# A change to a kernel

A Trainium2 kernel in raw Bass. Each change is traced through the code before it is run; then its result is given, and at the end why.

## The inputs

The reference program's inputs, by name, type and shape:

~~~text
L0_attn_x: float32 [8, 512, 128]
L0_attn_Wq: float32 [128, 128]
L0_attn_bq: float32 [128]
L0_attn_Wk: float32 [128, 8]
L0_attn_bk: float32 [8]
L0_attn_Wv: float32 [128, 8]
L0_attn_bv: float32 [8]
L0_attn_Wo: float32 [128, 128]
L0_attn_bo: float32 [128]
L0_ffn_Wqkv: float32 [6, 128, 3072]
L0_ffn_q_scale: float32 [6, 64]
L0_ffn_k_scale: float32 [6, 64]
L0_ffn_Wo: float32 [6, 1024, 128]
L0_ffn_ln_g: float32 [6, 128]
L0_ffn_ln_b: float32 [6, 128]
L0_ffn_W1: float32 [6, 128, 682]
L0_ffn_b1: float32 [6, 682]
L0_ffn_W2: float32 [6, 341, 128]
L0_ffn_b2: float32 [6, 128]
~~~

## The kernel

This version passes the check below. Parts that the changes do not touch are left out, as marked.

~~~python
from contextlib import ExitStack
import numpy as np
import concourse.bass as bass
from concourse.bass import OrderedEngineSet
from concourse import mybir
from concourse.alu_op_type import AluOpType as ALU
ACT = mybir.ActivationFunctionType
AX = mybir.AxisListType
F32 = mybir.dt.float32
F32R = mybir.dt.float32r
BF16 = mybir.dt.bfloat16
I32 = mybir.dt.int32
P = 128
B, S, D = 8, 512, 128
TILES = S // P
MQA_H, MQA_D = 16, 8
DEPTH, H, DH = 6, 16, 64
INNER = H * DH
WINDOW = 32
FF = int(D * 4 * 2 / 3)
FC = -(-FF // P)
FR = FF - (FC - 1) * P
BIAS_ROW = 96
QK_SCALE = 8.0
# ... lines 25 to 29 left out
    def __init__(self, semaphore, per, ahead=1):
        self.sem, self.per, self.credit = semaphore, per, per * ahead
    def at(self, k, cycle):
        return cycle * self.per + (self.credit + k)
def rotary_tables():
    half = np.arange(0, DH, 2, dtype=np.float32)
# ... lines 36 to 40 left out
    scale = np.power(base[None, :].astype(np.float64), power[:, None].astype(np.float64))
    cos, sin = np.cos(freqs.astype(np.float64)), np.sin(freqs.astype(np.float64))
    both = lambda a, b: np.concatenate([a, b], -1)
    q_scale, k_scale = QK_SCALE / ROOT_SCALE, 1.0 / ROOT_SCALE
# ... lines 45 to 49 left out
PER_GROUP = MQA_H // GROUPS
HEADS = B * MQA_H
QKV_W = D + 2 * MQA_D
SCORE_SCALE = float(np.float32(1.0) / np.sqrt(np.float32(MQA_D)))
# ... lines 54 to 56 left out
PROB_AT = {0: 0, 1: 512, 3: 896, 2: 1024}
PROB_BANKS = ((0,), (1, 3), (2,))
# ... lines 59 to 64 stand in the diff
def steps():
    for n in range(FIRST_STEP, LAST_STEP):
        yield n, n // MQA_H, n % MQA_H
def batch_of(b):
    return 0 <= b < B
def fills(m):
# ... lines 71 to 77 stand in the diff
        def bank(name):
            return ctx.enter_context(nc.psum_tensor(name, [P, 512], F32))
        def sem(name):
            return semaphore("a_" + name)
        x_tok, xT = c["x_tok"], c["xT"]
# ... lines 83 to 97 left out
        kT = [sb(f"a_kT{p}", [P, PER_GROUP, S], F32R) for p in range(2)]
# ... lines 99 to 102 left out
        attn, attnT = sb("a_attnb", [P, TILES, D]), sb("a_attnTb", [P, S])
        o, y = sb("a_ob", [P, TILES, D]), sb("a_yb", [P, TILES, D])
        score = [bank("a_score0"), bank("a_score1")]
# ... lines 106 to 111 stand in the diff
        stats_done = [sem(f"stats{k}") for k in range(3)]
        var_done = [sem(f"var{k}") for k in range(3)]
        rstd_done = [sem(f"rstd{k}") for k in range(3)]
        xn_done, xnT_full, xnT_done = sem("xn"), sem("xnT_full"), sem("xnT")
        qkv_full, hi_done, lo_done, again_done = sem("qkv_full"), sem("hi"), sem("lo"), sem("again")
# ... lines 117 to 125 left out
        o_done, x2_done, y_done, yT_full, yT_done = sem("o"), sem("x2"), sem("y"), sem("yT_full"), sem("yT")
        block = ctx.enter_context(nc.Block())
        @block.sync
        def _(sp):
# ... lines 130 to 143 left out
            sp.dma_start(wo[:, :], weights["Wo"]).then_inc(wo_loaded, 16)
            for e in credits:
                sp.sem_inc(e.sem, e.credit)
            sp.wait_ge(zeroed, 2)
            sp.wait_ge(selected, 8)
            for n in range(1, P // WINDOW):
# ... lines 150 to 160 stand in the diff
        def _(pool):
            pool.wait_ge(zeroed, 1)
# ... lines 163 to 224 left out
            def negated_maxima(group):
# ... lines 226 to 229 left out
                nc.gpsimd.tensor_scalar(qa[b % 2][:, :, heads, 24], row_max[:, :, heads], -1.0, None,
                                        ALU.mult).then_inc(m_hi, 1)
# ... lines 232 to 240 stand in the diff
                if n == FIRST_STEP:
# ... lines 242 to 431 left out
        def _(act):
            def copy(out, in_):
                return nc.scalar.activation(out, in_, ACT.Copy)
# ... lines 435 to 489 left out
            def between(n, b, h):
# ... lines 491 to 506 left out
                if batch_of(old):
                    if h == 8:
                        attn_turned(old)
                    elif h == 12:
# ... lines 511 to 522 stand in the diff
            nc.vector.memset(c["ident_bf"][:, :], 0.0)
# ... lines 524 to 531 left out
            nc.vector.memset(c["ones"][:, :], 1.0).then_inc(zeroed, 1)
            dve.wait_ge(zeroed, 1)
            nc.vector.memset(minus_row[0:1, :], 0.0).then_inc(no_rows, 1)
            nc.vector.tensor_copy(ones_r[:, :], c["ones"][:, :])
            def other_constants():
                nc.vector.memset(c["mean_of"][:, :], 1.0 / D)
                nc.vector.memset(c["guess_bias"][:, :], GUESS_BIAS)
# ... lines 539 to 548 stand in the diff
                    last.then_inc(stats_done[norm], 1)
# ... lines 550 to 595 left out
            def lo_parts(b, u):
# ... lines 597 to 599 left out
                qkv = near[:, 0:2 * QKV_W].rearrange("p (t n) -> p t n", t=2)
# ... lines 601 to 620 left out
            def weighted(group):
# ... lines 622 to 625 left out
                if g == 0:
                    at_least(dve, oT_full, b)
                width = PER_GROUP * MQA_D
                nc.vector.tensor_tensor(
# ... lines 630 to 635 stand in the diff
                    split_biases()
                    other_constants()
                    dve.wait_ge(padded, 1)
# ... lines 639 to 667 left out
                if h % PER_GROUP == 3 and 0 <= group < B * GROUPS:
# ... lines 669 to 680 stand in the diff
HS = PER * P
STEPS = B * HALVES
LEAD = 2
G_COL, B_COL = 2 * FC, 2 * FC + 1
# ... lines 685 to 687 left out
ROOT_SCALE = 16.0
LAST_COPIED = (("q_T", "k_T"), ("q_T", "k_T"))
LAG = 2
# ... lines 691 to 700 left out
NEXT_WEIGHTS = {
    "Act": {(-2, "aQq:3"): "hi_q0", (-2, "MK:1"): "hi_k0", (-2, "bQk:3"): "hi_k1", (-2, "GEL"): "hi_q1",
# ... lines 703 to 709 stand in the diff
    "PE": "Tq:30 Y:0 mean:13 Y:1 X:28 Tk:30 V:28 S:30 var:13 X:29 spread:13 Y:2 V:29 Tq:31 W:29 Tk:31 GG:13 "
    "AA:13 S:31 X:30 F4:13 V:30 Y:3 mean:14 var:14 X:31 Y:4 spread:14 V:31 GG:14 AA:14 Y:5 Y:6 W:31 F4:14 "
# ... lines 712 to 727 left out
def tokens(engine):
    for token in CYCLE[engine].split():
        name, _, t = token.partition(":")
        yield token, name, int(t) if t else 0
def slots():
    found, at = {}, 0
# ... lines 734 to 739 left out
SLOT = slots()
def in_cycle(name, t):
    return next(at for _, n, at in tokens("PE") if n == name and (at - t) % PER == 0)
# ... lines 743 to 749 stand in the diff
        tile = None if at is None else (PER * at + t if name not in FFN else PER * (at - LAG))
        if end is None and at is not None and at >= STEPS - HALVES:
            pieces = NEXT_WEIGHTS.get(engine, {}).get((at - STEPS, token), "").split()
            steps += [((piece,), None, "", 1) for piece in pieces]
        if tile is not None and (tile < begin or (end is not None and tile >= end)):
# ... lines 755 to 768 stand in the diff
    at = STEPS - 1
    for token in LAST[engine].split():
        name, _, n = token.partition(":")
# ... lines 772 to 774 left out
        same = [(t, x) for x, kind, t in tokens(engine) if kind == name and (name in FFN or (int(n) - t) % PER == 0)]
        t, steady = same[0]
        at = int(n) + LAG if name in FFN else (int(n) - t) // PER
        yield at, (name,), t, steady
def layer_events(sem):
# ... lines 780 to 782 left out
    return {
# ... lines 784 to 787 left out
        **each("masked", "s_full", "row_max", "shifted", "exp", "denom", "recip", "weights", "pT_full", "pT", "pv_full", "oT"),
        **once("w_full", "x_mid", "xf", "mean_full", "centred", "f_square", "var_full", "f_var", "f_rstd", "spread_full", "xn", "xn_hi",
# ... lines 790 to 822 stand in the diff
        def banks(name):
# ... lines 824 to 839 stand in the diff
        newton, exp_table = sb("newton_b", [P, 2 * H]), sb("exp_table", [P, 1])
        by_cos, by_sin = sb("by_cos", [P, 2, 2, INNER]), sb("by_sin", [P, 2, INNER])
        qT = sb("qTb", [P, 2, PAIRS, P])
        kT = sb("kTb", [P, PAIRS, HS])
# ... lines 844 to 849 left out
        weights, attnT = sb("weightsb", [P, PAIRS, 2, KEYS]), sb("attnT", [P, PAIRS, HS])
        xf, xc, fsq = sb("xfb", [P, HS + 1]), sb("xcb", [P, HS]), sb("fsqb", [P, HS])
        xn_hi, xn_lo = sb("xn_hib", [P, HS], F32R), sb("xn_lob", [P, HS], F32R)
        f_var, f_rstd = sb("f_varb", [P, PER]), sb("f_rstdb", [P, PER])
        hidden = sb("hidden", [P, FC, HS])
        proj, score = banks("proj"), banks("score")
# ... lines 856 to 867 stand in the diff
        normalised, summed, stored, x_loaded = sem("o_normalised"), sem("o_summed"), sem("o_stored"), sem("o_x_loaded")
        AT_ONCE = QKV // S
# ... lines 870 to 872 left out
        def wait_tile(eng, name, t, when, k=1):
            base, p = when
            eng.wait_ge(e[name].sem, e[name].at((t + PER * p) * (e[name].per // PER) + k, base))
        def wait_halves(eng, name, t, when):
            wait_tile(eng, name, t, when, 2)
        def heads_half(kind):
            half = "ab".index(kind[0])
            return half, slice(half * INNER // 2, (half + 1) * INNER // 2)
        def wait_half(eng, name, when, k=1):
            base, p = when
            eng.wait_ge(e[name].sem, e[name].at((p - LAG) * e[name].per + k, base))
        def wait_pair(eng, name, t, when, k=1):
            base, p = when
            eng.wait_ge(e[name].sem, e[name].at((p + t // PER) * e[name].per + k, base))
        def residual_of(u):
            b, first, n = UNITS[u]
# ... lines 889 to 895 stand in the diff
            return squares[:, u % 2 * S:u % 2 * S + UNITS[u][2] * P]
# ... lines 897 to 907 left out
        def run(eng, name, step, new_layer=lambda layer: None, last_layer=lambda: None):
# ... lines 909 to 918 left out
            one = OrderedEngineSet([eng.engine])
# ... lines 920 to 922 left out
            with nc.body(f"{name}_layer_loop", valid_engines=one):
                layer = nc.snap(registers, min_val=0, max_val=DEPTH - 2)
# ... lines 925 to 938 left out
            for at in range(STEPS - HALVES, STEPS - 1):
                cycle((base, at), None, DEPTH - 1, at, 0, PER * STEPS)
            for at, s_, t, token in last_steps(name):
                step(s_, t, token, (base, at), None, DEPTH - 1)
# ... lines 943 to 950 stand in the diff
        def _(sp):
            def step(s_, t, token, when, b, new):
                kind = s_[0]
                if kind == "VM":
                    moved = e[f"v_moved{t % PER}"].sem
                    wait_tile(sp, "v", t, when)
                    sp.sem_inc(sp_ready, 1)
                    wait_tile(sp, "pv_full", t - 2, when)
                    sp.sem_inc(sp_ready, 1)
# ... lines 960 to 962 left out
                    for a in range(2):
                        rows = a * KEYS
                        out, in_ = v_win[:, t % 2, :, :, :], v[:, tile, a, :, :]
                        sp.dma_start(out[rows:rows + WINDOW, 0], v[P - WINDOW:P, before, a, :, :]).then_inc(moved, 16)
                        sp.dma_start(out[rows + WINDOW:rows + KEYS, 0], in_[0:WINDOW]).then_inc(moved, 16)
# ... lines 968 to 970 left out
                elif kind == "LO":
                    if t is not None:
                        wait_pair(sp, "w_full", t, when)
                        sp.sem_inc(sp_ready, 1)
                    for c_ in range(2):
# ... lines 976 to 1012 stand in the diff
                for n, limit in enumerate((c["three"], c["twelve"])):
                    if n:
                        wait_tile(pool, "newton", t, when, 4)
                    nc.gpsimd.tensor_tensor(z, y, y, ALU.mult).then_inc(e["newton"].sem, 1)
                    wait_tile(pool, "newton", t, when, 4 * n + 1)
                    nc.gpsimd.tensor_tensor(z, z, x, ALU.mult).then_inc(e["newton"].sem, 1)
                    wait_tile(pool, "newton", t, when, 4 * n + 2)
                    nc.gpsimd.tensor_tensor(z, limit[:, :], z, ALU.subtract).then_inc(e["newton"].sem, 1)
                    wait_tile(pool, "newton", t, when, 4 * n + 3)
                    nc.gpsimd.tensor_tensor(y, y, z, ALU.mult).then_inc(e["newton" if n == 0 else "norm"].sem, 1)
            def step(s_, t, token, when, b, new):
                kind = s_[0]
                w_, j, p = kind[-1], "qk".find(kind[-1]), when[1]
# ... lines 1026 to 1031 left out
                elif kind in ("Mq", "Mk"):
# ... lines 1033 to 1036 left out
                    nc.gpsimd.tensor_tensor(heads, heads, inverse, ALU.mult).then_inc(e[f"{w_}_ready"].sem, 1)
                elif kind == "PN":
# ... lines 1039 to 1041 left out
                    nc.gpsimd.tensor_tensor(heads(weights), heads(probs), recip[:, t % 2, :].unsqueeze(2)
                                            .broadcast_to([P, H, KEYS]), ALU.mult).then_inc(e["weights"].sem, 1)
# ... lines 1044 to 1056 stand in the diff
                    nc.gpsimd.tensor_scalar(xb[:, :], xc[:, :], gain, shift, ALU.mult, ALU.add).then_inc(e["xb"].sem, 1)
                elif kind == "Xl":
                    wait_half(pool, "xb", when)
                    wait_half(pool, "xn_hi", when)
                    nc.gpsimd.tensor_tensor(xn_lo[:, :], xb[:, :], xn_hi[:, :].bitcast(F32), ALU.subtract)\
                        .then_inc(e["xn_lo"].sem, 1)
# ... lines 1063 to 1070 left out
                    nc.gpsimd.tensor_tensor(residual_of(t), residual_of(t), normal_of(t), ALU.add).then_inc(summed, 1)
                elif kind == "FP":
# ... lines 1073 to 1106 stand in the diff
                if name in FFN:
                    return event, k - LAG * e[event].per
# ... lines 1109 to 1111 left out
            def take(token, name, t, when):
                slot = SLOT[token]
                if slot in user:
                    event, k = user[slot]
# ... lines 1116 to 1121 left out
            def step(s_, t, token, when):
                kind = s_[0]
                w_ = kind[-1]
                if kind[1:] in ("Pq", "Pk", "Pv"):
                    part = PART[w_]
                    half, _ = heads_half(kind)
                    if w_ != "q":
                        wait_tile(pe, f"{'qk'[part - 1]}_rotated", t, when, 1 + half)
# ... lines 1130 to 1133 left out
                    cols = slice(part * INNER + half * 512, part * INNER + half * 512 + 512)
# ... lines 1135 to 1168 left out
                    wait_tile(pe, "weights", t, when)
# ... lines 1170 to 1248 left out
                    last.then_inc(e["y_full"].sem, 1)
# ... lines 1250 to 1265 left out
            one = OrderedEngineSet([pe.engine])
# ... lines 1267 to 1269 left out
            for at, s_, t, token in last_steps("PE"):
                next_cycle(at - now)
                now = at
# ... lines 1273 to 1279 stand in the diff
                kind = s_[0]
                w_, p = kind[-1], when[1]
                if kind == "XSa":
                    wait_halves(act, "v_proj", t - 2, when)
                    slot = slice((t % PER) * P, (t % PER + 1) * P)
                    wait_tile(act, "xs", t - 2, when)
                    copy(xs[low, slot], columns(b, p, t, low, 0, P))
                    copy(xs[high, slot], columns(b, p, t, high, -1, P - 1)).then_inc(e["xs_in"].sem, 1)
                    wait_tile(act, "xs_in", t, when)
                    copy(xs_hi[:, slot], xs[:, slot]).then_inc(e["xs_hi"].sem, 1)
                elif kind[1:] in ("Qq", "Qk"):
                    half, cols = heads_half(kind)
# ... lines 1292 to 1338 left out
                elif kind == "NO":
# ... lines 1340 to 1360 stand in the diff
                    copy(xf[low, 0:HS], columns(b, p, -PER * LAG, low, 0, HS))
                    if where(b, p, -PER * LAG)[1] == 0:
                        copy(xf[high, 0:HS + 1], columns(b, p, -PER * LAG, high, -1, HS)).then_inc(e["xf"].sem, 1)
                    else:
                        copy(xf[high, 0:1], xf[high, HS:HS + 1])
                        copy(xf[high, 1:HS], columns(b, p, -PER * LAG, high, 0, HS - 1)).then_inc(e["xf"].sem, 1)
                elif kind == "FSQ":
                    wait_half(act, "centred", when)
# ... lines 1369 to 1375 stand in the diff
                elif kind == "GEL":
                    wait_half(act, "gate_full", when)
                    for k in range(FC):
                        n = P if k < FC - 1 else FR
                        nc.scalar.activation(hidden[0:n, k, :], ring[SLOT["GG"]][0:n, k * HS:(k + 1) * HS], ACT.Gelu,
                                             bias=col[0:n, FC + k:FC + k + 1]).then_inc(e["gelu"].sem, 1)
                    nc.scalar.activation(exp_table[:, :], c["minus_half"][:, 0:1], ACT.Exp)
            act.wait_ge(written, 1)
# ... lines 1384 to 1390 stand in the diff
                if kind[1:] in ("Cq", "Ck"):
# ... lines 1392 to 1400 stand in the diff
                    wait_tile(dve, f"{w_}_square", t, when, 1 + half)
                    heads = of_heads(proj[:, cols])
# ... lines 1403 to 1407 left out
                    nc.vector.tensor_tensor(swapped, heads, table(1), ALU.mult).then_inc(e[f"{w_}_rotated"].sem, 1)
# ... lines 1409 to 1424 left out
                    wait_tile(dve, "weights", t - 1, when)
# ... lines 1426 to 1436 left out
                elif kind == "WX":
                    wait_pair(dve, "w_full", t, when)
                    x = columns(b, p, t + 1 - PER, every, 0, HS)
                    nc.vector.tensor_tensor(x, ring[SLOT[f"W:{in_cycle('W', t)}"]][:, 0:HS], x, ALU.add)\
                        .then_inc(e["x_mid"].sem, 1)
# ... lines 1442 to 1450 stand in the diff
                    for i in range(n):
# ... lines 1452 to 1493 left out
                                                       op1=ALU.mult).then_inc(e["gated"].sem, 1)
# ... lines 1495 to 1499 left out
def program(nc, a, out_dram):
    with ExitStack() as ctx:
        def sb(name, shape, dt=F32):
            return ctx.enter_context(nc.sbuf_tensor(name, shape, dt))
        def sem(name):
            return ctx.enter_context(nc.semaphore(name))
        c = {
# ... lines 1507 to 1510 left out
            "exp_warm": sb("exp_warm", [P, 1]),
# ... lines 1512 to 1530 stand in the diff
    from concourse.bass_utils import run_bass_kernel_spmd
# ... lines 1532 to 1539 left out
~~~

## The check

Each version is built for the chip and then run in the instruction-level simulator with its race detector on. The run must end, and the outputs must be finite and agree with the reference within bounds. A version can fail by a data race, a semaphore race, a deadlock, NaN or inf, wrong values, a read of memory that it has not written, or a refusal by the build. The simulator fills memory that was never written with NaN and refuses most reads of bytes that still belong to an earlier tile.

## Change 1, to the kernel above

~~~diff
--- before.py
+++ after.py
@@ -59,6 +59,12 @@
 PROBS_W = 1280
 NO_SCORES = HEADS - AHEAD
 FIRST_STEP, LAST_STEP = -MQA_H, HEADS + 2 * MQA_H + 6
+PIECES = ("q0", "q1", "k0", "k1", "v0", "v1")
+FF_PARTS = 2
+SPLITS = [("qkv", layer, k) for layer in range(DEPTH - 1, 0, -1) for k in range(len(PIECES))] \
+    + [("w1", layer, k) for layer in range(DEPTH) for k in range(FF_PARTS)] + [("qkv", 0, k) for k in range(len(PIECES))]
+SPLIT_AT = [MQA_H * b + h for b in range(B) for h in (1, 5, 7, 9, 13, 15)]
+TURN_AT = (5, 6, 12, 13)
 def at_least(eng, semaphore, n):
     if n > 0:
         eng.wait_ge(semaphore, n)
@@ -71,7 +77,12 @@
     if not 0 <= m < HEADS:
         return ()
     return (3, FILLS * m), (2, FILLS * m + 1), (1, FILLS * m + 2)
-def mqa_stage(nc, c, semaphore, weights, x_in, credits, arrived, residual, first_layer):
+def piece_of(i):
+    kind, layer, k = SPLITS[i]
+    slot, turn = i % len(PIECES), i // len(PIECES)
+    n = INNER // 2 if kind == "qkv" else FF
+    return kind, layer, k, slot, turn, slice(slot * (INNER // 2), slot * (INNER // 2) + n)
+def mqa_stage(nc, c, semaphore, weights, x_in, credits, ready, kept, of_layer, tables_in, residual):
     with ExitStack() as ctx:
         def sb(name, shape, dt=F32):
             return ctx.enter_context(nc.sbuf_tensor(name, shape, dt))
@@ -106,6 +117,11 @@
         scoreT = [bank("a_scoreT0"), bank("a_scoreT1"), bank("a_scoreT2")]
         near, out_bank, values = bank("a_near"), bank("a_out_bank"), bank("a_values")
         pvT = values[:, :].rearrange("p (t h s) -> p t h s", t=TILES, h=PER_GROUP)
+        tables = sb("a_tables", [P, 4, TILES, DH])
+        qs, ks = sb("a_qs", [P, DH]), sb("a_ks", [P, DH])
+        split_moved = [sem(f"split_moved{k}") for k in range(len(PIECES))]
+        split_hi, split_lo = sem("split_hi"), sem("split_lo")
+        tables_loaded, turned_by, turns_stored = sem("tables_loaded"), sem("turned_by"), sem("turns_stored")
         x_loaded = [sem("x_loaded"), sem("x_others_loaded")]
         w_loaded, wo_loaded, stored, spread = sem("w_loaded"), sem("wo_loaded"), sem("stored"), sem("spread")
         no_rows, bias_done, zeroed, selected, padded, v_ones = sem("no_rows"), sem("bias"), sem("zeroed"), sem("selected"), sem("padded"), sem("v_ones")
@@ -150,11 +166,49 @@
                 rows = slice(n * WINDOW, (n + 1) * WINDOW)
                 for mask in ("mask_win", "mask_first"):
                     sp.dma_start(c[mask][rows, :], c["mask_win"][0:WINDOW, :]).then_inc(spread, 16)
-            first_layer(sp)
-            for b in range(B):
-                sp.wait_ge(x2_done, b + 1)
-                sp.dma_start(residual[:, b * TILES:(b + 1) * TILES, :], x_tok[:, b * TILES:(b + 1) * TILES, :])\
-                    .then_inc(stored, 16)
+            for k in range(4):
+                sp.dma_start(tables[:, k, :, :], tables_in[k].rearrange("(t p) d -> p t d", p=P)).then_inc(tables_loaded, 16)
+            def load_split(i):
+                kind, layer, k, slot, turn, cols = piece_of(i)
+                at_least(sp, split_moved[slot], 32 * turn)
+                if kind == "qkv":
+                    in_ = of_layer["Wqkv"][layer, :, k * (INNER // 2):(k + 1) * (INNER // 2)]
+                else:
+                    in_ = of_layer["W1"][layer, :, k * FF:(k + 1) * FF]
+                sp.dma_start(ready["in"][:, cols], in_).then_inc(split_moved[slot], 16)
+            def store_split(i):
+                kind, layer, k, slot, turn, cols = piece_of(i)
+                sp.wait_ge(split_lo, i + 1)
+                if kind == "qkv":
+                    out = kept["qkv"][layer, :, k * (INNER // 2):(k + 1) * (INNER // 2)]
+                else:
+                    out = kept["w1"][layer, :, k, :]
+                sp.dma_start(out, ready["lo"][:, cols].bitcast(F32)).then_inc(split_moved[slot], 16)
+            def load_scales(layer):
+                at_least(sp, turned_by, 4 * (DEPTH - 1 - layer))
+                sp.dma_start(qs[:, :], of_layer["q_scale"][layer:layer + 1].broadcast_to([P, DH])).then_inc(tables_loaded, 16)
+                sp.dma_start(ks[:, :], of_layer["k_scale"][layer:layer + 1].broadcast_to([P, DH])).then_inc(tables_loaded, 16)
+            def store_turns(layer):
+                sp.wait_ge(turned_by, 4 * (DEPTH - layer))
+                sp.dma_start(kept["turns"][layer], ready["turns"][:, :, :, :].rearrange("p k t d -> p (k t d)"))\
+                    .then_inc(turns_stored, 16)
+            for n, b, h in steps():
+                for i, at in enumerate(SPLIT_AT):
+                    if n == at - 4:
+                        load_split(i)
+                    if n == at + 2 and SPLITS[i][:2] != ("qkv", 0):
+                        store_split(i)
+                if batch_of(b) and b < DEPTH and h == 1:
+                    load_scales(DEPTH - 1 - b)
+                if batch_of(b) and b < DEPTH - 1 and h == 14:
+                    store_turns(DEPTH - 1 - b)
+                if batch_of(b - 2) and h == 5:
+                    sp.wait_ge(x2_done, b - 1)
+                    sp.dma_start(residual[:, (b - 2) * TILES:(b - 1) * TILES, :], x_tok[:, (b - 2) * TILES:(b - 1) * TILES, :])\
+                        .then_inc(stored, 16)
+            for slot in range(len(PIECES)):
+                sp.wait_ge(split_moved[slot], 32 * (len(SPLITS) // len(PIECES) - 1) + 16)
+            sp.wait_ge(turns_stored, 16 * (DEPTH - 1))
             sp.wait_ge(spread, 16 * 2 * (P // WINDOW - 1))
             sp.wait_ge(stored, 16 * B)
         @block.gpsimd
@@ -232,9 +286,19 @@
                 pool.wait_ge(m_hi, group + 1)
                 nc.gpsimd.tensor_tensor(qa[b % 2][:, :, heads, 25], row_max[:, :, heads],
                                         qa[b % 2][:, :, heads, 24].bitcast(F32), ALU.add).then_inc(m_done, 1)
+            def rotation_table(layer, n):
+                turn = DEPTH - 1 - layer
+                if n == 0:
+                    at_least(pool, turns_stored, 16 * turn)
+                    pool.wait_ge(tables_loaded, 16 * 4 + 32 * (turn + 1))
+                scale = qs if n < 2 else ks
+                nc.gpsimd.tensor_tensor(ready["turns"][:, n, :, :], tables[:, n, :, :],
+                                        scale[:, :].unsqueeze(1).broadcast_to([P, TILES, DH]), ALU.mult).then_inc(turned_by, 1)
             for n, b, h in steps():
                 if 0 <= n < HEADS:
                     causal(n)
+                if batch_of(b) and b < DEPTH and h in TURN_AT:
+                    rotation_table(DEPTH - 1 - b, TURN_AT.index(h))
                 if h % PER_GROUP == 1 and 0 <= (n + AHEAD) // PER_GROUP < B * GROUPS:
                     negated_maxima((n + AHEAD) // PER_GROUP)
                 next_, new, older = b + 2, b + 1, b - 2
@@ -511,12 +575,18 @@
                         output(old)
                 if batch_of(oldest) and h == 4:
                     output_turned(oldest)
+            def split_high(i):
+                kind, layer, k, slot, turn, cols = piece_of(i)
+                act.wait_ge(split_moved[slot], 32 * turn + 16)
+                copy(ready["hi"][:, cols], ready["in"][:, cols]).then_inc(split_hi, 1)
             for n, b, h in steps():
                 for k in range(3):
                     if k == 2:
                         between(n, b, h)
                     if 0 <= n < HEADS:
                         exps(n, k)
+                if n in SPLIT_AT:
+                    split_high(SPLIT_AT.index(n))
         @block.vector
         def _(dve):
             nc.vector.memset(c["ident"][:, :], 0.0)
@@ -539,10 +609,7 @@
                 nc.vector.memset(c["three"][:, :], 3.0 + GUESS_ERROR)
                 nc.vector.memset(c["twelve"][:, :], 12.0)
                 nc.vector.memset(c["mask_win"][0:WINDOW, :], 0.0)
-                nc.vector.memset(c["mask_first"][0:WINDOW, :], 0.0)
-                nc.vector.memset(arrived["w1"][:, :, :], 0.0)
-                nc.vector.memset(arrived["w2"][:, FC - 1, :], 0.0)
-                nc.vector.memset(arrived["ffn_col"][:, :], 0.0).then_inc(zeroed, 1)
+                nc.vector.memset(c["mask_first"][0:WINDOW, :], 0.0).then_inc(zeroed, 1)
             def statistics(norm, b, tiles, t):
                 last = nc.vector.bn_stats(stat6[:, norm, t, :], tiles[t])
                 if t == TILES - 1:
@@ -630,6 +697,11 @@
                     attn[:, :, g * width:(g + 1) * width].rearrange("p t (h d) -> p t h d", d=MQA_D),
                     pvT[:, :, :, 0:MQA_D], recip[:, g, :, :].unsqueeze(3).broadcast_to([P, TILES, PER_GROUP, MQA_D]),
                     ALU.mult).then_inc(attn_done, 1)
+            def split_low(i):
+                cols = piece_of(i)[-1]
+                dve.wait_ge(split_hi, i + 1)
+                nc.vector.tensor_tensor(ready["lo"][:, cols], ready["in"][:, cols], ready["hi"][:, cols].bitcast(F32),
+                                        ALU.subtract).then_inc(split_lo, 1)
             for n, b, h in steps():
                 if n == FIRST_STEP:
                     input_statistics(0)
@@ -669,12 +741,13 @@
                     weighted(group)
                 if batch_of(new) and h in (3, 4):
                     lo_parts(new, h - 3)
+                if n - 1 in SPLIT_AT:
+                    split_low(SPLIT_AT.index(n - 1))
 QKV = 3 * INNER
 PAIRS = H // 2
 HALF = PAIRS // 2
 KEYS = 2 * WINDOW
 WINDOWS = P // WINDOW
-LOADS = 9 + 2 * FC + 2
 PART = {"q": 0, "k": 1, "v": 2}
 HALVES = S // (2 * P)
 PER = TILES // HALVES
@@ -703,7 +776,7 @@
           (-1, "EV:1"): "hi_v0", (-1, "EK:0"): "hi_v1"},
     "DVE": {(-2, "XM"): "lo_q0", (-2, "AM"): "lo_q1", (-2, "WX:-1"): "lo_k1", (-2, "XN"): "lo_v0 lo_k0",
           (-1, "aCk:2"): "lo_v1"},
-    "Pool": {(-2, "Aq:3"): "turn_0", (-1, "Mk:0"): "turn_1", (-1, "Mq:1"): "turn_2", (-1, "Mk:1"): "turn_3"},
+    "SP": {(-2, "VM:1"): "Tq", (-1, "VM:0"): "Tk", (2, "VM:0"): "FC F2"},
 }
 UNITS = [(b, 0, TILES) for b in range(B - 1)] + [(B - 1, h * PER, PER) for h in range(HALVES)]
 LAST = {
@@ -743,7 +816,7 @@
 def steps_of(engine, at=None, begin=0, end=None):
     steps = []
     if at == -LEAD:
-        steps += [((piece,), None, "", 0) for piece in " ".join(NEXT_WEIGHTS.get(engine, {}).values()).split()]
+        steps += [((piece,), None, "", 0) for piece in ("FC", "F2") if engine == "SP"]
     if at == -LEAD and engine == "SP":
         steps.append((("LO",), None, "", 0))
     for token, name, t in tokens(engine):
@@ -755,14 +828,12 @@
             continue
         if engine == "Act" and name == "EO" and tile is not None and tile % (PER * STEPS) == 0:
             steps.append((("NO",), 0, "", tile // (PER * STEPS)))
-        if engine == "Pool" and name == "FP" and at is not None and at % STEPS == LAG and end is None:
-            steps.append((("NL",), 0, "", at // STEPS))
         steps.append(((name,), t, token, 0 if tile is None else tile // (PER * STEPS)))
         if tile is None:
             continue
         if (engine, name) == ("SP", "VM") and tile == PER * STEPS + 1 and end is None:
             steps.append((("LO",), t - 2, "", 1))
-        if at % STEPS == LAG and end is None and (engine, name) == ("Act", "FSQ"):
+        if at % STEPS == LAG and end is None and (engine, name) in (("Act", "FSQ"), ("DVE", "FV")):
             steps.append((("NF",), 0, "", at // STEPS))
     return steps
 def last_steps(engine):
@@ -790,33 +861,10 @@
                "xn_lo", "xb", "gate_full", "up_full", "y_full", "x_new"),
         "gelu": Events(sem("gelu"), FC, LEAD + 1), "gated": Events(sem("gated"), FC, LEAD + 1),
     }
-def load_layer(sp, arrived, w, layer):
-    one = bass.ds(layer, 1)
-    flat = lambda x: x.rearrange("a n -> (a n)")
-    def load(out, in_):
-        sp.dma_start(out, in_).then_inc(arrived["loaded"], 16)
-    for k in range(2):
-        half = slice(k * QKV // 2, (k + 1) * QKV // 2)
-        load(arrived["qkv"][:, half], w["Wqkv"][one, :, half].rearrange("a k n -> (a k) n"))
-    for k in range(2):
-        load(arrived["w1"][:, k, 0:FF], w["W1"][one, :, k * FF:(k + 1) * FF].rearrange("a k n -> (a k) n"))
-        for j in range(FC):
-            n = P if j < FC - 1 else FR
-            load(arrived["ffn_col"][0:n, k * FC + j:k * FC + j + 1],
-                 flat(w["b1"][one, k * FF + j * P:k * FF + j * P + n]).rearrange("(n a) -> n a", a=1))
-    load(arrived["w2"][:, 0:FC - 1, :], w["W2"][one, 0:(FC - 1) * P, :].rearrange("a (c p) n -> p (a c) n", p=P))
-    load(arrived["w2"][0:FR, FC - 1, :], w["W2"][one, (FC - 1) * P:FF, :].rearrange("a p n -> (a p) n"))
-    load(arrived["w2"][BIAS_ROW:BIAS_ROW + 1, FC - 1, :], w["b2"][one])
-    load(arrived["ffn_col"][:, G_COL:G_COL + 1], flat(w["ln_g"][one]).rearrange("(n a) -> n a", a=1))
-    load(arrived["ffn_col"][:, B_COL:B_COL + 1], flat(w["ln_b"][one]).rearrange("(n a) -> n a", a=1))
-    load(arrived["qs"][:, :], w["q_scale"][one].broadcast_to([P, DH]))
-    load(arrived["ks"][:, :], w["k_scale"][one].broadcast_to([P, DH]))
-def arriving(sb, sem):
-    return {"qkv": sb("in_qkv", [P, QKV]), "w1": sb("in_w1", [P, 2, FC * P]), "w2": sb("in_w2", [P, FC, D]),
-            "ffn_col": sb("in_ffn_col", [P, 2 * FC + 2]),
-            "qs": sb("in_qs", [P, DH]), "ks": sb("in_ks", [P, DH]), "tables": sb("tables_sb", [P, 4, TILES, DH]),
-            "loaded": sem("w_arrived"), "tables_loaded": sem("tables_loaded")}
-def layers_stage(nc, c, e, w, arrived, residual, out_dram):
+def ready_weights(sb):
+    return {"in": sb("in_qkv", [P, QKV]), "hi": sb("qkv_hi", [P, QKV], F32R), "lo": sb("qkv_lo", [P, QKV], F32R),
+            "turns": sb("turns", [P, 4, TILES, DH])}
+def layers_stage(nc, c, e, w, prepared, kept, residual, out_dram):
     with ExitStack() as ctx:
         def sb(name, shape, dt=F32):
             return ctx.enter_context(nc.sbuf_tensor(name, shape, dt))
@@ -824,16 +872,13 @@
             return ctx.enter_context(nc.psum_tensor(name, [P, 2 * 512], F32))
         def sem(name):
             return ctx.enter_context(nc.semaphore(name))
-        in_qkv, in_w1, in_w2, in_col = arrived["qkv"], arrived["w1"], arrived["w2"], arrived["ffn_col"]
-        in_qs, in_ks = arrived["qs"], arrived["ks"]
-        tables, loaded, tables_loaded = arrived["tables"], arrived["loaded"], arrived["tables_loaded"]
-        qkv_hi, qkv_lo = sb("qkv_hi", [P, QKV], F32R), sb("qkv_lo", [P, QKV], F32R)
+        in_qkv, qkv_hi, qkv_lo, turns = (prepared[x] for x in ("in", "hi", "lo", "turns"))
+        in_lo, in_w1, in_w1_lo = sb("in_lo", [P, QKV]), sb("in_w1", [P, 2, FC * P]), sb("in_w1_lo", [P, 2, FC * P])
         wo = sb("wo", [P, INNER // P, D])
         w1_hi, w1_lo = sb("w1_hi", [P, 2, FC * P], F32R), sb("w1_lo", [P, 2, FC * P], F32R)
         col, w2 = sb("ffn_col", [P, 2 * FC + 2]), sb("w2", [P, FC, D])
         xb = sb("xbb", [P, HS])
         gain, shift = col[:, G_COL:G_COL + 1], col[:, B_COL:B_COL + 1]
-        turns = sb("turns", [P, 4, TILES, DH])
         xs, xs_hi, xs_lo = sb("xsb", [P, HS]), sb("xs_hib", [P, HS], F32R), sb("xs_lob", [P, HS], F32R)
         squares = sb("squares", [P, INNER])
         sums, floors, norms = sb("sumsb", [P, 2, 2, H, 2]), sb("floors", [P, 2, 2 * H]), sb("norms", [P, 2, 2 * H])
@@ -856,12 +901,11 @@
         ring = [banks("ring0"), banks("ring1")]
         padded, ready, sp_ready = sem("padded"), sem("pe_ready"), sem("sp_ready")
         pool_ready = sem("pool_ready")
-        wo_loaded, p_w2 = sem("wo_loaded"), sem("p_w2")
-        p_hi, p_lo = ({x: sem(f"p_{part}_{x}") for x in ("q0", "q1", "k0", "k1", "v0", "v1")} for part in ("hi", "lo"))
-        p_w1_hi, p_col, p_used = sem("p_w1_hi"), sem("p_col"), sem("p_used")
-        p_w1_lo = sem("p_w1_lo")
+        wo_loaded, qkv_loaded, w1_loaded, p_ffn = sem("wo_loaded"), sem("qkv_loaded"), sem("w1_loaded"), sem("p_ffn")
+        p_qkv = {x: sem(f"p_{x}") for x in PIECES}
+        p_w1_hi, p_w1_lo = sem("p_w1_hi"), sem("p_w1_lo")
+        p_turns = {w_: sem(f"p_turns_{w_}") for w_ in "qk"}
         written = sem("s_written")
-        p_turns = sem("p_turns")
         stat6, stat = sb("o_stat6", [P, 2, TILES, 6]), sb("o_stat", [P, 2, TILES, 2])
         o_var, o_rstd = sb("o_var", [P, 2, TILES]), sb("o_rstd", [P, 2, TILES])
         turned, stats, var_done, rstd_done = sem("o_turned"), sem("o_stats"), sem("o_vard"), sem("o_rstdd")
@@ -889,7 +933,7 @@
             if b < AT_ONCE:
                 return in_qkv[:, b * S + first * P:b * S + (first + n) * P]
             at = (b - AT_ONCE) * S + first * P
-            return tables[:, :, :, :].rearrange("p k t d -> p (k t d)")[:, at:at + n * P]
+            return in_lo[:, at:at + n * P]
         def turned_of(u):
             return proj[:, u % 2 * 512:u % 2 * 512 + UNITS[u][2] * P]
         def normal_of(u):
@@ -943,8 +987,10 @@
         def columns_of(x):
             at = PART[x[0]] * INNER + int(x[1]) * (INNER // 2)
             return slice(at, at + INNER // 2)
-        def all_loaded(new):
-            return new * (16 * LOADS) + 16 * LOADS
+        def high_done(new):
+            return new * 2 + 1
+        def low_done(new):
+            return new * 2 + 2
         def of_heads(x):
             return x.rearrange("p (h a d) -> p h a d", a=2, d=DH // 2)
         @block.sync
@@ -976,37 +1022,96 @@
                         half = w["Wo"][bass.ds(new, 1), c_ * INNER // 2:(c_ + 1) * INNER // 2, :]
                         sp.dma_start(wo[c_ * DH:(c_ + 1) * DH, :, :], half.rearrange("l (u d) n -> d (l u) n", d=DH))\
                             .then_inc(wo_loaded, 16)
+                elif kind in ("Tq", "Tk"):
+                    w_, j = kind[1], "qk".index(kind[1])
+                    wait_halves(sp, f"{w_}_rotated", PER * STEPS - 1 - PER * when[1], when)
+                    sp.sem_inc(sp_ready, 1)
+                    n = 2 * TILES * DH
+                    sp.dma_start(turns[:, 2 * j:2 * j + 2, :, :].rearrange("p k t d -> p (k t d)"),
+                                 kept["turns"][bass.ds(new, 1), :, j * n:(j + 1) * n].rearrange("l p n -> (l p) n"))\
+                        .then_inc(p_turns[w_], 16)
+                else:
+                    ffn_weights(kind, t, when, new)
+            def ffn_weights(kind, t, when, new):
+                one = bass.ds(new, 1)
+                flat = lambda x: x.rearrange("a n -> (a n)")
+                inside = when[1] >= STEPS
+                if kind == "F2":
+                    if inside:
+                        wait_half(sp, "y_full", when, 0)
+                        sp.sem_inc(sp_ready, 1)
+                    sp.dma_start(w2[:, 0:FC - 1, :], w["W2"][one, 0:(FC - 1) * P, :].rearrange("a (c p) n -> p (a c) n", p=P))\
+                        .then_inc(p_ffn, 16)
+                    sp.dma_start(w2[0:FR, FC - 1, :], w["W2"][one, (FC - 1) * P:FF, :].rearrange("a p n -> (a p) n")).then_inc(p_ffn, 16)
+                    sp.dma_start(w2[BIAS_ROW:BIAS_ROW + 1, FC - 1, :], w["b2"][one]).then_inc(p_ffn, 16)
+                elif kind == "FC":
+                    if inside:
+                        wait_half(sp, "gated", when, 0)
+                        sp.sem_inc(sp_ready, 1)
+                    for k in range(2):
+                        for j in range(FC):
+                            n, first = P if j < FC - 1 else FR, k * FF + j * P
+                            sp.dma_start(col[0:n, k * FC + j:k * FC + j + 1],
+                                         flat(w["b1"][one, first:first + n]).rearrange("(n a) -> n a", a=1)).then_inc(p_ffn, 16)
+                    for at, x in ((G_COL, "ln_g"), (B_COL, "ln_b")):
+                        sp.dma_start(col[:, at:at + 1], flat(w[x][one]).rearrange("(n a) -> n a", a=1)).then_inc(p_ffn, 16)
+            def load_first_ffn_weights(layer):
+                one = bass.ds(layer, 1)
+                for k in range(2):
+                    sp.dma_start(in_w1[:, k, 0:FF], w["W1"][one, :, k * FF:(k + 1) * FF].rearrange("a k n -> (a k) n"))\
+                        .then_inc(w1_loaded, 16)
+                sp.dma_start(in_w1_lo[:, :, 0:FF], kept["w1"][one, :, :, :].rearrange("l p k n -> (l p) k n")).then_inc(w1_loaded, 16)
             def new_layer(layer):
-                sp.wait_ge(p_used, layer + 1)
+                one = bass.ds(layer + 1, 1)
+                for x in PIECES:
+                    sp.wait_ge(p_qkv[x], low_done(layer))
                 sp.sem_inc(sp_ready, 1)
-                load_layer(sp, arrived, w, layer + 1)
+                for k in range(2):
+                    half = slice(k * QKV // 2, (k + 1) * QKV // 2)
+                    sp.dma_start(in_qkv[:, half], w["Wqkv"][one, :, half].rearrange("a k n -> (a k) n")).then_inc(qkv_loaded, 16)
+                    sp.dma_start(in_lo[:, half], kept["qkv"][one, :, half].rearrange("a k n -> (a k) n")).then_inc(qkv_loaded, 16)
+                sp.wait_ge(p_w1_hi, layer + 1)
+                sp.sem_inc(sp_ready, 1)
+                sp.wait_ge(p_w1_lo, layer + 1)
+                sp.sem_inc(sp_ready, 1)
+                load_first_ffn_weights(layer + 1)
             def last_layer():
-                for x in p_lo:
-                    sp.wait_ge(p_lo[x], DEPTH)
-                sp.wait_ge(p_turns, DEPTH * 4)
+                for x in PIECES:
+                    sp.wait_ge(p_qkv[x], low_done(DEPTH - 1))
                 sp.sem_inc(sp_ready, 1)
                 sp.dma_start(in_qkv[:, :].rearrange("p (n d) -> p n d", d=D), residual[:, 0:AT_ONCE * TILES, :])\
                     .then_inc(x_loaded, 16)
-                sp.dma_start(tables[:, :, :, :].rearrange("p k t d -> p (k t d)").rearrange("p (n d) -> p n d", d=D),
+                sp.dma_start(in_lo[:, 0:(B - AT_ONCE) * S].rearrange("p (n d) -> p n d", d=D),
                              residual[:, AT_ONCE * TILES:B * TILES, :]).then_inc(x_loaded, 16)
-            sp.wait_ge(padded, 2)
+            for x in PIECES:
+                sp.sem_inc(p_qkv[x], 2)
+            for w_ in "qk":
+                sp.sem_inc(p_turns[w_], 16)
+            sp.wait_ge(padded, 3)
+            load_first_ffn_weights(0)
             run(sp, "SP", step, new_layer, last_layer)
             for u, (b, first, n) in enumerate(UNITS):
                 sp.wait_ge(summed, u + 1)
                 sp.dma_start(out_dram[b].rearrange("(t p) d -> p t d", p=P)[:, first:first + n, :],
                              residual_of(u).rearrange("p (t d) -> p t d", d=D)).then_inc(stored, 16)
             sp.wait_ge(stored, 16 * len(UNITS))
-            sp.wait_ge(loaded, DEPTH * 16 * LOADS)
+            sp.wait_ge(qkv_loaded, (DEPTH - 1) * 64)
+            sp.wait_ge(w1_loaded, DEPTH * 48)
+            sp.wait_ge(p_ffn, DEPTH * 176)
             sp.wait_ge(wo_loaded, DEPTH * 32)
         @block.gpsimd
         def _(pool):
-            nc.gpsimd.memset(kT[:, :, :], 0.0)
+            nc.gpsimd.memset(kT[:, :, HS - WINDOW:HS], 0.0)
             nc.gpsimd.memset(sums[:, :, :, :, 1], L2_EPS2)
-            for n in range(TILES):
-                nc.gpsimd.memset(v[:, n, :, :, :], 1.0)
+            nc.gpsimd.memset(w2[:, FC - 1, :], 0.0)
+            for x in (in_w1, in_w1_lo):
+                nc.gpsimd.memset(x[:, :, FF:FC * P], 0.0)
+            nc.gpsimd.memset(col[:, :], 0.0)
             nc.gpsimd.memset(hidden[:, FC - 1, :], 0.0).then_inc(padded, 1)
             pool.wait_ge(padded, 1)
             nc.gpsimd.memset(hidden[BIAS_ROW:BIAS_ROW + 1, FC - 1, :], 1.0).then_inc(padded, 1)
+            pool.wait_ge(padded, 2)
+            nc.gpsimd.memset(v[P - WINDOW:P, TILES - 1, :, :, :], 0.0).then_inc(padded, 1)
             def inverse_roots(t, when):
                 x, y, z = floors[:, t % 2, :], norms[:, t % 2, :], newton[:, :]
                 wait_tile(pool, "guess", t, when)
@@ -1044,13 +1149,14 @@
                 elif kind == "XSd":
                     if b is None and (PER * p + t) % (PER * STEPS) == 0:
                         for half in "01":
-                            pool.wait_ge(p_lo["q" + half], new + 1)
+                            pool.wait_ge(p_qkv["q" + half], low_done(new))
                     wait_tile(pool, "xs_hi", t, when)
                     slot = slice((t % PER) * P, (t % PER + 1) * P)
                     nc.gpsimd.tensor_tensor(xs_lo[:, slot], xs[:, slot], xs_hi[:, slot].bitcast(F32),
                                             ALU.subtract).then_inc(e["xs"].sem, 1)
                 elif kind == "XL":
                     if b is None and p % STEPS == LAG:
+                        pool.wait_ge(p_ffn, new * 176 + 176)
                         pool.wait_ge(p_w1_lo, new + 1)
                     wait_half(pool, "xn", when)
                     pool.sem_inc(pool_ready, 1)
@@ -1073,34 +1179,11 @@
                     wait_half(pool, "f_var", when)
                     nc.gpsimd.tensor_tensor(f_rstd[:, :], f_var[:, :], c["minus_half"][:, 0:PER],
                                             ALU.pow).then_inc(e["f_rstd"].sem, 1)
-                elif kind[:3] == "lo_":
-                    x = kind[3:]
-                    cols = columns_of(x)
-                    pool.wait_ge(p_hi[x], new + 1)
-                    nc.gpsimd.tensor_tensor(qkv_lo[:, cols], in_qkv[:, cols], qkv_hi[:, cols].bitcast(F32),
-                                            ALU.subtract).then_inc(p_lo[x], 1)
-                elif kind[:5] == "turn_":
-                    n = int(kind[5:])
-                    pool.wait_ge(loaded, all_loaded(new))
-                    if p >= 0:
-                        wait_halves(pool, "q_rotated" if n < 2 else "k_rotated", PER * STEPS - 1 - PER * p, when)
-                    scale = in_qs if n < 2 else in_ks
-                    nc.gpsimd.tensor_tensor(turns[:, n, :, :], tables[:, n, :, :],
-                                            scale[:, :].unsqueeze(1).broadcast_to([P, TILES, DH]), ALU.mult).then_inc(p_turns, 1)
-                elif kind == "NL":
-                    pool.wait_ge(p_col, new + 1)
-                    pool.wait_ge(p_w1_hi, new + 1)
-                    nc.gpsimd.tensor_tensor(w1_lo[:, :, :], in_w1[:, :, :], w1_hi[:, :, :].bitcast(F32), ALU.subtract)\
-                        .then_inc(p_w1_lo, 1)
-                    pool.wait_ge(p_w1_lo, new + 1)
-                    pool.wait_ge(p_w2, new + 1)
-                    pool.sem_inc(p_used, 1)
-            pool.wait_ge(padded, 2)
-            pool.wait_ge(tables_loaded, 16 * 4)
+            pool.wait_ge(padded, 3)
             run(pool, "Pool", step)
         @block.tensor
         def _(pe):
-            pe.wait_ge(padded, 2)
+            pe.wait_ge(padded, 3)
             user = {}
             def release(name, t):
                 event, k = RELEASE[name]
@@ -1273,7 +1356,7 @@
                 step(s_, t, token, ((DEPTH - 1) * STEPS + at, 0))
         @block.scalar
         def _(act):
-            act.wait_ge(padded, 2)
+            act.wait_ge(padded, 3)
             def copy(out, in_):
                 return nc.scalar.activation(out, in_, ACT.Copy)
             def step(s_, t, token, when, b, new):
@@ -1340,21 +1423,14 @@
                     act.wait_ge(wo_loaded, new * 32 + 32)
                 elif kind[:3] == "hi_":
                     x = kind[3:]
-                    act.wait_ge(loaded, all_loaded(new))
-                    if when[1] >= 0:
-                        event, tile = f"{x[0]}_proj", PER * STEPS - 1 - PER * p
-                        wait_tile(act, event, tile, when, 1 + int(x[1]))
+                    act.wait_ge(qkv_loaded, new * 64)
+                    wait_tile(act, f"{x[0]}_proj", PER * STEPS - 1 - PER * p, when, 1 + int(x[1]))
                     cols = columns_of(x)
-                    copy(qkv_hi[:, cols], in_qkv[:, cols]).then_inc(p_hi[x], 1)
+                    copy(qkv_hi[:, cols], in_qkv[:, cols]).then_inc(p_qkv[x], 1)
                 elif kind == "NF":
-                    act.wait_ge(loaded, all_loaded(new))
-                    wait_half(act, "gated", when, 0)
-                    wait_half(act, "xn_lo", when, 0)
-                    copy(col[:, :], in_col[:, :]).then_inc(p_col, 1)
+                    act.wait_ge(w1_loaded, new * 48 + 48)
                     wait_half(act, "up_full", when, 0)
                     copy(w1_hi[:, :, :], in_w1[:, :, :]).then_inc(p_w1_hi, 1)
-                    wait_half(act, "y_full", when, 0)
-                    copy(w2[:, :, :], in_w2[:, :, :]).then_inc(p_w2, 1)
                 elif kind == "XF":
                     wait_half(act, "centred", when, 0)
                     wait_half(act, "x_mid", when)
@@ -1369,7 +1445,7 @@
                     nc.scalar.activation(fsq[:, :], xc[:, :], ACT.Square).then_inc(e["f_square"].sem, 1)
                 elif kind == "XH":
                     if b is None and p % STEPS == LAG:
-                        act.wait_ge(p_col, new + 1)
+                        act.wait_ge(p_ffn, new * 176 + 176)
                     wait_half(act, "xn", when)
                     nc.scalar.activation(xn_hi[:, :], xc[:, :], ACT.Identity, scale=gain, bias=shift)\
                         .then_inc(e["xn_hi"].sem, 1)
@@ -1384,7 +1460,7 @@
             run(act, "Act", step)
         @block.vector
         def _(dve):
-            dve.wait_ge(padded, 2)
+            dve.wait_ge(padded, 3)
             def step(s_, t, token, when, b, new):
                 kind = s_[0]
                 w_, j, p = kind[-1], "qk".find(kind[-1]), when[1]
@@ -1392,9 +1468,9 @@
                     half, cols = heads_half(kind)
                     tile = where(b, p, t)[1]
                     if half == 0 and b is None and (PER * p + t) % (PER * STEPS) == 0:
-                        dve.wait_ge(p_turns, new * 4 + (2 if w_ == "q" else 4))
+                        dve.wait_ge(p_turns[w_], new * 16 + 16)
                         for x in "01":
-                            dve.wait_ge(p_lo[("k" if w_ == "q" else "v") + x], new + 1)
+                            dve.wait_ge(p_qkv[("k" if w_ == "q" else "v") + x], low_done(new))
                     if half == 0:
                         wait_tile(dve, f"{w_}_T_full", t - 2, when)
                         wait_tile(dve, f"{w_}_added", t - 1, when)
@@ -1442,9 +1518,11 @@
                 elif kind[:3] == "lo_":
                     x = kind[3:]
                     cols = columns_of(x)
-                    dve.wait_ge(p_hi[x], new + 1)
-                    nc.vector.tensor_tensor(qkv_lo[:, cols], in_qkv[:, cols], qkv_hi[:, cols].bitcast(F32),
-                                            ALU.subtract).then_inc(p_lo[x], 1)
+                    dve.wait_ge(p_qkv[x], high_done(new))
+                    nc.vector.tensor_copy(qkv_lo[:, cols], in_lo[:, cols]).then_inc(p_qkv[x], 1)
+                elif kind == "NF":
+                    dve.wait_ge(p_w1_hi, new + 1)
+                    nc.vector.tensor_copy(w1_lo[:, :, :], in_w1_lo[:, :, :]).then_inc(p_w1_lo, 1)
                 elif kind == "YS":
                     n = UNITS[t][2]
                     dve.wait_ge(turned, t + 1)
@@ -1512,19 +1590,17 @@
             "mask_win": sb("mask_win", [P, 512], BF16), "mask_first": sb("mask_first", [P, 512], BF16),
         }
         layers = layer_events(sem)
-        arrived = arriving(sb, sem)
+        prepared = ready_weights(sb)
         ffn_inputs = {n: a["L0_ffn_" + n] for n in FFN_INPUTS}
-        def first_layer(sp):
-            for k in range(4):
-                sp.dma_start(arrived["tables"][:, k, :, :], a["tables"][k].rearrange("(t p) d -> p t d", p=P))\
-                    .then_inc(arrived["tables_loaded"], 16)
-            load_layer(sp, arrived, ffn_inputs, 0)
+        dram = lambda name, *shape: nc.dram_tensor(name, shape, F32, kind="Internal").ap()
+        kept = {"qkv": dram("qkv_low", DEPTH, P, QKV), "w1": dram("w1_low", DEPTH, P, FF_PARTS, FF),
+                "turns": dram("turns_kept", DEPTH, P, 4 * TILES * DH)}
         residual = nc.dram_tensor("residual", (P, B * TILES, D), F32, kind="Internal").ap()
         with nc.sbuf_tensor("x_tok", [P, B * TILES, D], F32) as x_tok:
             c["x_tok"] = x_tok
             mqa_stage(nc, c, sem, {n: a["L0_attn_" + n] for n in ("Wq", "bq", "Wk", "bk", "Wv", "bv", "Wo", "bo")},
-                      a["L0_attn_x"], layers.values(), arrived, residual, first_layer)
-        layers_stage(nc, c, layers, ffn_inputs, arrived, residual, out_dram)
+                      a["L0_attn_x"], layers.values(), prepared, kept, ffn_inputs, a["tables"], residual)
+        layers_stage(nc, c, layers, ffn_inputs, prepared, kept, residual, out_dram)
 FFN_INPUTS = ("Wqkv", "q_scale", "k_scale", "Wo", "ln_g", "ln_b", "W1", "b1", "W2", "b2")
 def kernel(**inputs):
     import concourse.bacc as bacc
~~~

### Trace

1. Hunks in order.
- Constants: `PIECES` (6), `SPLITS` (30+12+6 = 48), `SPLIT_AT` (8×6 = 48), `TURN_AT`, `piece_of` (slot i%6, 512 columns each).
- `mqa_stage`: new `tables`, `qs`, `ks`; semaphores `split_moved[6]`, `split_hi`, `split_lo`, `tables_loaded`, `turned_by`, `turns_stored`.
- SP: split loads and stores through `ready["in"/"lo"]` and DRAM `kept`, scale loads, turn stores, moved residual store.
- Pool `rotation_table`, Act `split_high`, DVE `split_low`; DVE memsets of `arrived` removed.
- `NEXT_WEIGHTS`/`steps_of`: SP tokens Tq, Tk, FC, F2; DVE "NF"; Pool "NL" removed.
- `layers_stage`: `in_lo`, `in_w1`, `in_w1_lo`; `p_qkv`, `p_turns`, `p_ffn`, `qkv_loaded`, `w1_loaded`.
- Pool memsets: `kT` narrowed, `v` ones replaced by one zero memset, `w2`, `col`, padding added; `padded` goes to 3.
- `program`: `prepared`, `kept`.

2. Split counts. Slot 0: i=0 load gives 16, `split_high` waits 16, store gives 32; i=6 load waits `32 * turn` = 32. i=30 is w1 layer 0, slot 0, turn 5, 341 columns. i=42..47 are qkv layer 0 in slots 0..5, turn 7, not stored: final 7×32+16 = 240, equal to `32 * (48 // 6 - 1) + 16`. These slots match `columns_of`, so `qkv_hi`/`qkv_lo` enter the layers stage holding layer 0.

3. Is a slot reused too early? load(i) waits for store(i-6), which waited `split_lo >= i-5`. That DVE subtract read `in` and `hi` and itself waited `split_hi`. So the overwrite of `in`, then `hi` (after the load), then `lo` follows by chain. Store(i-6) is issued at step at-14, load(i) at at-4, so SP does not wait on its own later DMA. SP at step n waits only for work of step n-1 or before on other engines. The `x2_done` wait at h=5 of batch b+2 depends on producer lines that are left out.

4. Rotation tables. At b=0, h=1 `load_scales(5)` brings `tables_loaded` to 64+32 = 96; Pool waits `64 + 32*(turn+1)` = 96, the full count. The next loads wait `turned_by >= 4`, so 128 is again a full count. `store_turns(5)` waits 4; Pool's turn 1 waits `turns_stored >= 16`. Five stores give 80, as the final wait says. Layer 0 remains in `turns`. `kept["turns"][0]` and `kept["qkv"][0]` are never written; the qkv reads use layer+1, and Tq/Tk are appended with offset 1, so they read layer ≥ 1.

5. `p_qkv`. SP credits 2 = `low_done(0)`. For new=1 Act waits `qkv_loaded >= 64` (four DMAs, full), increments to 3 = `high_done(1)`; DVE increments to 4. `new_layer(layer)` waits `low_done(layer)` before reloading `in_qkv`, `in_lo`. The DVE copy of `in_lo` is ordered after its load through Act's wait. `p_turns` is credited 16, then +16 per layer; `new*16+16` agrees.

6. `p_ffn`: FC issues 2×3+2 = 8 DMAs, F2 issues 3; 11×16 = 176, so `new*176+176` is the full count. Does key (2, "VM:0") fire? It needs at − STEPS = 2, and `steps_of` is written for `at // STEPS` ≥ 1 with `at % STEPS == LAG`, so at = 18 is reached in the looped cycle. `inside` then waits on `gated` and `y_full`. Act's XH waits for 176 more, which needs the previous layer's last `y_full`; that PE work does not depend on XH of this half. The driver lines 909–938 are left out. `w1_loaded`: 3×16 = 48 per layer, and both readers are awaited before reload.

7. Is the DMA into `col`/`w2` ordered after Pool's memsets? SP waits `padded >= 3` before `run`. The increment at 1 sits on the last memset of the group, and `pool.wait_ge(padded, 1)` and 2 chain the rest. `w2[:, FC-1]` rows 85..95 and 97..127 are zeros, `in_w1` columns 341..383 are zeros. This closes.

8. The narrowed `kT` memset. `kT` is [P, PAIRS, HS] with HS = 256; now only columns 224..255 are zeroed. For tile 0 the previous window lies there; the other columns are presumably filled by the evacuation of the Tk transposes. Those lines (1292–1338) are left out, so the point stays open.

9. The removed `v` memset. Before: `memset(v[:, n, :, :, :], 1.0)` for all four tiles. After: only `v[96:128, 3]`, set to 0. The printed VM reads `v[P - WINDOW:P, before, a, :, :]` and `in_[0:WINDOW]` of `v[:, tile, a, :, :]`, whole last dims. For the first tile `before` is plausibly tile 3, which the new memset covers. Is part of `v` a ones column that the evacuation never writes? The shape of `v` and the EV copy are left out. The printed code points away from it: the events hold separate `denom` and `recip`, and Pool forms `weights = probs × recip` before the pv matmul, so no ones column is needed for denominators. With a ∈ {0,1}, 8 pairs and 64 dims, `v` would be exactly INNER wide. Those first-tile keys are masked, so zero times a small weight stays finite.

10. Legality of new operands. `tensor_copy(qkv_lo, in_lo)` writes F32R from F32 on DVE, as `ones_r` is written. The store uses `ready["lo"].bitcast(F32)` into F32 DRAM, so no cast occurs on the SP queue; the Trainium skill, DMA page, states that a float32r source is read as float32. All loads go into F32 tiles. The Pool memset starts at partition 96 and spans 32 partitions. Register-indexed DRAM reads of internal tensors use `bass.ds`.

11. Space per partition. Outer: `qkv_hi`, `qkv_lo` add 24 KiB to the MQA stage, while `in_w1`, `in_w2` (4.5 KiB) leave; `turns` replaces outer `tables`, and local `tables` adds 4 KiB: about +24 KiB. Layers stage: `in_lo` +12 KiB, `in_w1_lo` +3 KiB, `tables` −4 KiB, `in_w2` −1.5 KiB: about +9 KiB. The totals cannot be formed from printed lines.

12. Other orderings. DRAM `kept` stores are all awaited at the end of the MQA SP block. In `last_layer`, AT_ONCE = 6 and `in_lo[:, 0:1024]` takes two batches after `low_done(5)` = 12. Removed waits: Act's NF wait on `xn_lo` guarded Pool's read of `gain`/`shift` in `col`; SP now waits `gated`, which follows the matmuls on `xn_lo`. `w1_lo` is rewritten after `p_w1_hi`, which follows `up_full`. Tq waits for both halves of the last `q_rotated`. SP register pressure rises with the many `bass.ds` DMAs; the limit is not shown.

13. Forecast. Every printed count agrees and no certain fault appears. Open risks, by order met: SBUF growth or register use at build, then an unwritten part of `kT` or `v`, then an SP ordering deadlock in unseen driver lines. The riskiest new access is the direct DMA into `col` and `w2`, closed by `wait_half(sp, "gated", when, 0)` and `wait_half(sp, "y_full", when, 0)`. A pass is expected.

Verdict before the run: it passes the check (chance of passing: 62 in 100).

### Result

The version passed the check. It also gave the right result on a Trainium2 chip.

## Why change 1 passed

A near version failed with a data race:

~~~text
RaceCondition: Serialization hazard (Pool instruction with Q7 core 0 writing SBUF partitions 96-111 then Pool instruction with Q7 core 6 writing SBUF partitions 96-111): the earlier instruction is Pool instruction #531 and engine Pool is only synchronized with Pool instructions through #530 when the current instruction issues; two Q7 cores both reading, or both writing, the same 16 SBUF partitions at the same time can corrupt data and hang the Pool engine (seen on trn2 hardware). Make the Pool engine wait for the earlier instruction's completion before it issues the current one.
Earlier instruction:
[cut]
~~~

From that version to this one:

~~~diff
--- before.py
+++ after.py
@@ -1104,11 +1104,11 @@
             nc.gpsimd.memset(kT[:, :, HS - WINDOW:HS], 0.0)
             nc.gpsimd.memset(sums[:, :, :, :, 1], L2_EPS2)
-            nc.gpsimd.memset(hidden[:, FC - 1, :], 0.0).then_inc(padded, 1)
-            pool.wait_ge(padded, 1)
-            nc.gpsimd.memset(hidden[BIAS_ROW:BIAS_ROW + 1, FC - 1, :], 1.0)
             nc.gpsimd.memset(w2[:, FC - 1, :], 0.0)
             for x in (in_w1, in_w1_lo):
                 nc.gpsimd.memset(x[:, :, FF:FC * P], 0.0)
-            nc.gpsimd.memset(col[:, :], 0.0).then_inc(padded, 1)
+            nc.gpsimd.memset(col[:, :], 0.0)
+            nc.gpsimd.memset(hidden[:, FC - 1, :], 0.0).then_inc(padded, 1)
+            pool.wait_ge(padded, 1)
+            nc.gpsimd.memset(hidden[BIAS_ROW:BIAS_ROW + 1, FC - 1, :], 1.0).then_inc(padded, 1)
             pool.wait_ge(padded, 2)
             nc.gpsimd.memset(v[P - WINDOW:P, TILES - 1, :, :, :], 0.0).then_inc(padded, 1)
~~~

The fragile place is the new run of Pool memsets opening `layers_stage`. In a Pool instruction the Q7 cores are counted from the operand's start partition. A memset starting at partition 96 therefore has core 0 on partitions 96-111, while a 128-partition memset has core 6 there. The rule comes from the message: two cores writing the same 16 partitions at once can corrupt data and hang Pool. It names partitions, not tensors, so it holds across different tensors. The Trainium skill, "GPSIMD Engine Reference", adds that consecutive Pool instructions are no barrier between cores.

In the near version, `memset(hidden[BIAS_ROW:BIAS_ROW + 1, FC - 1, :], 1.0)` (`BIAS_ROW = 96`) had no increment, and `memset(w2[:, FC - 1, :], 0.0)` followed directly. That fits core 0, then core 6. The message is cut before it prints #531, but the two versions differ only in these memsets, and the bias-row memset is the only one of them that starts at partition 96 and has no wait behind it, so it is #531.

The passing version puts all 128-partition memsets first. It fences both partition-96 memsets on each side: `pool.wait_ge(padded, 1)`, bias row, `pool.wait_ge(padded, 2)`, the `v[P - WINDOW:P, ...]` memset, then `pool.wait_ge(padded, 3)` before `run`. In the original kernel, the bias-row memset was last and sat between `pool.wait_ge(padded, 1)` and `pool.wait_ge(padded, 2)`.

The trace in hindsight. The reason was partly off: step 13 named the DMA into `col` and `w2` as riskiest and never considered the Q7 core hazard. Step 7 quoted the deciding waits, `pool.wait_ge(padded, 1)` and 2, but only to order SP's DMAs; step 10 judged the partition-96 memset for legality alone. 

Steps 3 (`x2_done`), 6 (driver, token key), 8 (`kT` fill), 9 (shape of `v`) and 11 (totals) rested on left-out lines or a guess. The build settles space and register use. The simulator run shows no deadlock and no unwritten read of `kT` or `v`; the chip run gave the right result.

To carry over. When Pool memsets are added or reordered, list each one's start partition. Check that a completion wait stands both before and after any whose start puts a different Q7 core on partitions that a neighbouring Pool instruction also writes, even in another tensor.
